# A change to a kernel

A Trainium2 kernel in raw Bass. Each change is traced through the code before it is run; then its result is given, and at the end why.

## The inputs

From the reference program:

~~~python
kernel_name = 'mk_conv_attn_hybrid_d2_conv_nchw256_r2_5fb6e2'
~~~

The reference program's inputs, by name, type and shape:

~~~text
x: float32 [8, 128, 32, 32]
L0_conv_bn_gamma: float32 [128]
L0_conv_bn_beta: float32 [128]
L0_conv_bn_mean: float32 [128]
L0_conv_bn_var: float32 [128]
L0_conv_dw_w: float32 [128]
L0_conv_pw_w: float32 [384, 128]
L0_conv_out_w: float32 [128, 128]
L0_conv_out_b: float32 [128]
L1_attn_w_qkv: float32 [384, 128]
L1_attn_w_proj: float32 [128, 128]
L1_attn_qn_w: float32 [2]
L1_attn_kn_w: float32 [2]
L1_ffn_Wr: float32 [128, 8]
L1_ffn_br: float32 [8]
L1_ffn_W1: float32 [8, 128, 128]
L1_ffn_b1: float32 [8, 128]
L1_ffn_g1: float32 [8, 128]
L1_ffn_be1: float32 [8, 128]
L1_ffn_m1: float32 [8, 128]
L1_ffn_v1: float32 [8, 128]
L1_ffn_W2: float32 [8, 128, 128]
L1_ffn_b2: float32 [8, 128]
L1_ffn_g2: float32 [8, 128]
L1_ffn_be2: float32 [8, 128]
L1_ffn_m2: float32 [8, 128]
L1_ffn_v2: float32 [8, 128]
L1_ffn_Wo: float32 [8, 128, 128]
L1_ffn_bo: float32 [8, 128]
~~~

## The kernel

This version passes the check below. Parts that the changes do not touch are left out, as marked.

~~~python
from contextlib import ExitStack
import concourse.bass as bass
from concourse import mybir
F32 = mybir.dt.float32
BF16 = mybir.dt.bfloat16
I32 = mybir.dt.int32
ACT = mybir.ActivationFunctionType
ALU = mybir.AluOpType
AX_X = mybir.AxisListType.X
ds = bass.ds
P = 128
B = 8
H = W = 32
T = H * W
HALF = T // 2
NT = T // P
NH0 = 4
D0 = P // NH0
NH1 = P // 2
NHB = B * NH1
NE = 8
HG = 4
NG = NHB // HG
BN_EPS0 = 1e-5
LN_EPS = 1e-5
RMS_EPS = 1e-6
BN_EPS = 1e-3
# ... lines 28 to 31 left out
INC = 16
QS = 256
STEPS = T // QS
SUB = 8
TURN = 2 * STEPS * SUB
GK = W
# ... lines 38 to 67 left out
HR = P // HG
# ... lines 69 to 92 left out
VC = HALF // NT
# ... lines 94 to 116 left out
PARAMS = ["L1_ffn_b1", "L1_ffn_g1", "L1_ffn_be1", "L1_ffn_m1", "L1_ffn_v1",
          "L1_ffn_b2", "L1_ffn_g2", "L1_ffn_be2", "L1_ffn_m2", "L1_ffn_v2"]
VECTORS = ["L0_conv_bn_gamma", "L0_conv_bn_beta", "L0_conv_bn_mean", "L0_conv_bn_var",
           "L0_conv_dw_w", "L0_conv_out_b"]
NPR = NE * len(PARAMS) + len(VECTORS)
def hybrid_kernel(nc, a, out):
    x_v = a["x"].rearrange("b c h w -> c b (h w)")
# ... lines 124 to 130 left out
    with ExitStack() as ctx:
        def sb(name, shape, dt=F32):
            return ctx.enter_context(nc.sbuf_tensor(name, shape, dt))
        def sem(name):
            return ctx.enter_context(nc.semaphore(name))
        X = sb("X", [P, B, T])
        WT = sb("WT", [P, 8 * P])
        ident = sb("ident", [P, P])
        mean_w = sb("mean_w", [P, P])
        causal = sb("causal", [P, P])
        PT = sb("PT", [P, NPR])
# ... lines 142 to 150 left out
        class Cut:
            def __init__(self, at=0):
                self.at = at
            def __call__(self, shape, dt=F32):
# ... lines 155 to 165 left out
                names = [f"d{i}" for i in range(len(shape))]
                if len(shape) > 1:
                    ap = ap.rearrange("p (" + " ".join(names) + ") -> p " + " ".join(names),
                                      **dict(zip(names[1:], shape[1:])))
# ... lines 170 to 176 stand in the diff
        parts[0:2] = [cut([6, T], BF16) for _ in range(2)]
        rest0 = [cut([T]) for _ in range(2)]
        cut = Cut()
        E0 = [cut([NT, NH0, QS]) for _ in range(2)]
        K1, K2 = [[cut([NH0, T], BF16) for _ in range(2)] for _ in range(2)]
        Q1, Q2 = [[cut([NH0, HALF], BF16) for _ in range(2)] for _ in range(2)]
        V0 = [cut([T]) for _ in range(2)]
        RS = [cut([NH0, QS], BF16) for _ in range(2)]
        sums = cut([QS])
        rec = cut([QS])
        rec_rest = cut([QS])
        rec_parts = cut([3, QS], BF16)
        maxima = cut([2, NH0, GK], BF16)
        spread = cut([NT, P], BF16)
        window = cut([2 * GK - RB])
        identb = cut([P], BF16)
        cut = Cut()
        V1 = [cut([NT, VW])]
        Qs, Ks = [[cut([T], BF16) for _ in range(2)] for _ in range(2)]
# ... lines 196 to 199 left out
        staged = [cut([HALF]) for _ in range(STAGED)]
# ... lines 201 to 219 left out
        cut = Cut(64 * 1024)
        xc0, sq0 = [cut([T]) for _ in range(2)]
        cut = Cut(80 * 1024)
# ... lines 223 to 225 left out
        cut = Cut(104 * 1024)
# ... lines 227 to 230 left out
        cut = Cut(in_p)
        wB = cut([NE, T])
        h1 = [cut([HALF]) for _ in range(2)]
        cut = Cut(in_h)
        bias_w, wT = [cut([T]) for _ in range(2)]
        cut = Cut()
        h2_first = [cut([HALF]) for _ in range(10)]
        cut = Cut(in_v)
        h2_first += [cut([HALF]) for _ in range(6)]
        cut = Cut(in_pl)
        pieces = [cut([KP, HALF]) for _ in range(PIECES // 2)]
        W2, Wo = [cut([NE, P]) for _ in range(2)]
        cut = Cut()
        pieces += [cut([KP, HALF]) for _ in range(PIECES // 2)]
        cut = Cut(in_c_late)
        h2w = [cut([HALF]) for _ in range(2)]
        res = [cut([HALF]) for _ in range(2)]
# ... lines 248 to 250 left out
        h2 = [cut([HALF]) for _ in range(2)]
        ps = ctx.enter_context(nc.psum_tensor("ps", [P, 8 * HALF], F32))
        def bank(k, n=1):
            return ps[:, k * HALF:(k + n) * HALF]
        c_scale0, c_bias0, c_wq, c_ck, c_t = 0, 1, 2, 4, 6
        c_A1, c_B1, c_A2, c_B2, c_sd = 8, 16, 24, 32, 40
        def cv(c, n=1):
            return CV[:, c:c + n]
        def param(name):
            if name in PARAMS:
                k = NE * PARAMS.index(name)
                return PT[:, k:k + NE]
            k = NE * len(PARAMS) + VECTORS.index(name)
            return PT[:, k:k + 1]
        def wt(what):
            k, n = {"q0": (0, P), "k0": (P, P), "v0": (2 * P, P), "out": (3 * P, P),
# ... lines 267 to 273 stand in the diff
        a_bn, a_mm, a_hi, a_rest, a_lo = [sem(n) for n in ("a_bn", "a_mm", "a_hi", "a_rest", "a_lo")]
        a_stored = [sem(f"a_stored_{k}") for k in range(3)]
        k_loaded = [sem("k_loaded_even"), sem("k_loaded_odd")]
        raw_k_loaded = [sem("raw_k_loaded_even"), sem("raw_k_loaded_odd")]
        raw_q_loaded = [sem("raw_q_loaded_low"), sem("raw_q_loaded_high")]
# ... lines 279 to 281 left out
        b_raw, b_max, b_moved, b_guard = [sem(n) for n in ("b_raw_scores", "b_max", "b_max_turned", "b_guard")]
# ... lines 283 to 303 left out
        f_mm, f_dve, f_exp, f_set = [sem(n) for n in ("f_mm", "f_dve", "f_exp", "f_set")]
        f_gate = sem("f_gate_stored")
        f_wb = [sem(f"f_wb_loaded_{e}") for e in range(NE)]
        f_biased = sem("f_biased")
# ... lines 308 to 317 stand in the diff
        E_LOADS = 4
        MASKS = [sum(j == t for j, t in units) for units in QUADS]
        D_LOADS = 2 * HG
        def wait(eng, s, v):
            if isinstance(v, int) and v <= 0:
                return
            eng.wait_ge(s, v)
        def turns(eng, body, drained):
            for i in range(B // 2):
                body(i, range(TURN))
            for k in range(TAIL + 1):
                body(B // 2, range(k, k + 1))
                drained(k)
        def in_range(i, k, lag):
            if not isinstance(i, int):
# ... lines 333 to 338 stand in the diff
                return
            eng.wait_ge(rs_loaded[st % 2], i * (STEPS * RS_LOADS * INC) + (st // 2 + 1) * (RS_LOADS * INC))
        class Steps:
            def __init__(self, s, names):
                self.s, self.names = s, names
            def after(self, eng, i, name):
                wait(eng, self.s, i * len(self.names) + self.names.index(name) + 1)
# ... lines 346 to 376 left out
        def half(ap, th):
            return ap[:, th * HALF:(th + 1) * HALF]
        def flat(ap):
            return ap.rearrange("p n t -> p (n t)")
        def rows(dram, n, r, k):
            return dram[r:r + k, n, :, :, :].rearrange("r a h t -> (a h) r t")
# ... lines 383 to 399 stand in the diff
                sp.wait_ge(a_lo, b * 2 + 2)
                sp.dma_start(parts0[b].rearrange("k p t -> p k t"), parts[b % 3]).then_inc(a_stored[b % 3], INC)
            def load_k_part(b, par, tile, r, kind, loaded):
                src = parts0[ds(b, 1), kind].rearrange("o (n i) t -> i (o n) t", n=NH0)
                sp.dma_start(tile[par][D0 * r:D0 * (r + 1), :, :], src).then_inc(loaded[par], INC)
            def load_raw_k(b, par):
                for r, tile in enumerate((K1, K2)):
                    load_k_part(b, par, tile, r, 3, raw_k_loaded)
            def load_rest_k(b, par):
                for tile, r, kind in ((K1, 1, 4), (K1, 2, 3), (K2, 0, 5), (K2, 2, 4)):
# ... lines 410 to 413 left out
            def load_q_part(b, th, tile, r, kind, loaded):
                src = parts0[ds(b, 1), kind, :, th * HALF:(th + 1) * HALF].rearrange("o (n i) t -> i (o n) t", n=NH0)
                sp.dma_start(tile[th][D0 * r:D0 * (r + 1), :, :], src).then_inc(loaded[th], INC)
            def load_raw_q(b, th):
                for r in range(2):
                    load_q_part(b, th, Q1, r, 0, raw_q_loaded)
            def load_rest_q(b, th):
                for tile, r, kind in ((Q1, 2, 1), (Q2, 2, 1), (Q2, 1, 2), (Q2, 0, 0)):
                    load_q_part(b, th, tile, r, kind, q_loaded)
            def load_q(b, th):
                load_raw_q(b, th)
# ... lines 425 to 427 left out
            def feed(i, last=False):
                for st in range(2 * STEPS):
                    g = i * (2 * STEPS) + st
                    par, q = st // STEPS, st % STEPS
                    b, sub = i * 2 + par, i * TURN + par * (TURN // 2)
                    if not (last and par == 1) and q == 1:
                        sp.wait_ge(b_qk, sub * 2 + 2 * SUB * (STEPS // 2))
                        load_q(b + 1, 0)
                    for r, part_made in enumerate((b_rhi, b_rmid, b_rlo)):
                        sp.wait_ge(part_made, g + 1)
                        for n in range(NH0):
                            sp.dma_start(RS[st % 2][GK * r:GK * (r + 1), n, :], rec_parts[GK * n:GK * (n + 1), r, :])\
                                .then_inc(rs_loaded[st % 2], INC)
                    if not (last and par == 1) and q == 2:
                        sp.wait_ge(b_qk, sub * 2 + TURN)
                        load_q(b + 1, 1)
                    first_image = isinstance(i, int) and i == 0 and par == 0
                    if q == 0 and not first_image and not (last and par == 1):
                        sp.wait_ge(b_qk, sub * 2)
# ... lines 447 to 462 stand in the diff
            load_k(1, 1)
            for i in range(B // 2):
                feed(i, last=i == B // 2 - 1)
            def store_stacks(n):
                for d in range(2):
                    q, k, r = hi_plane(d), hi_plane(2 + d), 6 * d
                    sp.dma_start(rows(qstack, n, r, 3), planes[:, q:q + 1, :].to_broadcast([P, 3, HALF]))\
                        .then_inc(c_stored, INC)
                    sp.dma_start(rows(qstack, n, r + 3, 2), planes[:, q + 1:q + 2, :].to_broadcast([P, 2, HALF]))\
# ... lines 472 to 503 left out
            for what, first, count in (("hi", 0, 3), ("mid", 3, 2)):
                for d in range(2):
                    C0A.after(sp, 0, f"{what}{d}")
                    plane = hi_plane(d) + (what == "mid")
                    sp.dma_start(rows(qstack, 0, 6 * d + first, count),
                                 planes0[:, plane:plane + 1, :].to_broadcast([P, count, HALF])).then_inc(c_stored, INC)
# ... lines 510 to 557 left out
            for e in range(NE):
                sp.dma_start(wB[:, e, :], gate[e:e + 1, :].to_broadcast([P, T])).then_inc(f_wb[e], INC)
# ... lines 560 to 575 left out
        def _(pool):
            pool.memset(ident[:, :], 0.0).then_inc(ident_set, 1)
# ... lines 578 to 616 left out
            def pool_b(i, only=None):
                for par in range(2) if only is None else [only]:
# ... lines 619 to 622 left out
                    else:
                        wait(pool, rs_loaded[1], i * (RS_LOADS * INC))
# ... lines 625 to 629 left out
            def pool_c0():
                def squares(k):
                    C0A.after(pool, 0, f"s{2 * k + 1}")
                    pool.tensor_tensor(xn0_h[k], xn0_h[k], spare0, ALU.add).then_inc(c0_pool, 1)
# ... lines 634 to 660 left out
            def pool_root(steps, n, p, t_sem, first, v, y, t):
                first()
                for j in (1, 2, 3):
# ... lines 664 to 669 left out
                    pool.tensor_scalar(t, t, -0.5, 1.5, ALU.mult, ALU.add).then_inc(t_sem, 1)
# ... lines 671 to 674 left out
            def pool_c(n):
# ... lines 676 to 681 left out
                for j, last in enumerate(("ssq", "ssk")):
# ... lines 683 to 687 left out
                    pool.tensor_tensor(xn_h[j], xn_h[j], scratch[j], ALU.add).then_inc(c_pool, 1)
# ... lines 689 to 691 left out
                for k, to in enumerate((spare, xn_h[1])):
                    pool.tensor_tensor(to, nrm[k], nrm[2 + k], ALU.mult).then_inc(c_pool, 1)
                CG.after(pool, m, "p1")
                pool.tensor_tensor(spare, spare, xn_h[1], ALU.add).then_inc(c_pool, 1)
# ... lines 696 to 705 left out
                if n + 1 < B:
                    pool_c(n + 1)
                if n:
                    pool_e(n - 1)
# ... lines 710 to 723 stand in the diff
            act.activation(wt("out"), w[:, 3 * P:4 * P], ACT.Copy).then_inc(w_copied, 1)
# ... lines 725 to 732 stand in the diff
                for k in range(2):
                    act.wait_ge(a_mm, b * 3 + k + 1)
                    act.activation(parts[par][:, 3 * k, :], bank(2 * k, 2), ACT.Copy).then_inc(a_hi, 1)
                act.wait_ge(a_mm, b * 3 + 3)
# ... lines 737 to 742 left out
            def act_b(i, subs):
                for k in subs:
                    K = i * TURN + k
                    if k % SUB == L_OUT % SUB and in_range(i, k, L_OUT):
                        g0 = (k - L_OUT) // SUB
                        act.wait_ge(b_pv, i * TURN + (g0 + 1) * SUB)
                        act.activation(Yall[:, ds(i * 2 + g0 // STEPS, 1), (g0 % STEPS) * QS:(g0 % STEPS + 1) * QS]
                                       .rearrange("p o t -> p (o t)"), bank(6)[:, 0:QS], ACT.Copy).then_inc(b_out, 1)
                    if k % NH0 == 0 and in_range(i, k, L_MOVE):
                        c = (k - L_MOVE) % TURN
                        q = c // SUB % STEPS
                        at = (q % 2) * QS + c // NH0 % 2 * P
                        act.wait_ge(b_moved, i * (TURN // NH0) + k // NH0)
# ... lines 756 to 758 left out
                    if k % SUB == 2 and in_range(i, k, L_SUM + SUB):
                        g = i * (2 * STEPS) + (k - L_SUM - SUB) // SUB
                        act.wait_ge(b_sum, g * SUB + SUB)
                        wait(act, b_rec, g)
                        act.activation(sums, bank(7)[:, 0:QS], ACT.Copy).then_inc(b_summed, 1)
                    if k % SUB == 3 and in_range(i, k, L_SUM + SUB + 1):
                        st = (k - L_SUM - SUB - 1) // SUB
                        act.wait_ge(b_rec, i * (2 * STEPS) + st + 1)
# ... lines 767 to 772 left out
                    if in_range(i, k, L_EXP):
# ... lines 774 to 777 left out
                        for hp in range(2):
                            act.wait_ge(b_qk, K * 2 + (hp + 1 - 2 * L_EXP))
                            wait(act, b_pv, K + (1 - L_EXP - 2 * SUB))
                            act.activation(E0[c // SUB % 2][:, c % SUB, 2 * hp:2 * hp + 2, :].rearrange("p n q -> p (n q)"),
                                           bank(2 + hp), ACT.Exp, scale=SCALE0).then_inc(b_exp, 1)
            def act_c0(k):
# ... lines 784 to 800 left out
                elif k == 9:
                    for j in range(2):
                        C0D.after(act, 0, f"v{'qk'[j]}")
                        act.activation(xn0_h[j], xn0_h[j], ACT.Sqrt).then_inc(c0_act, 1)
                    C0P.after(act, 0, "va")
                    act.activation(dev0, variances(bank(2), 0, NT), ACT.Sqrt, bias=eps_c[:, 0:1]).then_inc(c0_act, 1)
                elif k == 12:
                    for j, to in enumerate((spare0, sq0_h[0])):
                        C0D.after(act, 0, f"n{j}")
                        act.activation(to, nrm0[j], ACT.Abs, scale=cv(c_ck + j)).then_inc(c0_act, 1)
# ... lines 811 to 836 left out
            for f in range(NG * NC):
                act.wait_ge(d_qk, f + 1)
                wait(act, d_pv, (BPC * f + BPC - 1 - RING) // HG + 1)
                at = f % PRING * CW
                act.activation(PR1[:, at:at + CW], bank(BPC * (f % 2), BPC), ACT.Exp).then_inc(d_exp, 1)
            def relu1(p, k):
# ... lines 843 to 849 left out
                wait(act, g_h2, n - 1)
                act.activation(h1[k % 2], x, ACT.Relu, bias=cv(c_B1 + e), scale=cv(c_A1 + e)).then_inc(g_r1, 1)
            def relu2(p, k, to):
                n, e = p * (2 * NE) + k, k % NE
                act.wait_ge(g_h2, n + 1)
                act.activation(to, bank(2 + k % 2), ACT.Relu, bias=cv(c_B2 + e), scale=cv(c_A2 + e)).then_inc(g_r2, 1)
# ... lines 856 to 868 left out
                    if n - 1 >= 2 * NE + 2:
                        act.wait_ge(g_w, n - 2)
                    relu2((n - 1) // (2 * NE), k, h2[k % 2])
# ... lines 872 to 883 stand in the diff
                    pe.wait_ge(a_bn, b + 1)
                    for k, w in enumerate(("q0", "k0")):
                        wait(pe, a_rest, b * 2 + (k - 1))
# ... lines 887 to 897 stand in the diff
            pe.wait_ge(a_rest, B * 2)
            pe.wait_ge(b_const, 14)
            def sums_of(i, k, K):
                if in_range(i, k, L_SUM):
                    c = (k - L_SUM) % TURN
                    kb, sl = c % SUB, c // SUB % 2
                    if kb == 0:
                        wait(pe, b_summed, i * (2 * STEPS) + (k - L_SUM) // SUB)
                    pe.wait_ge(b_exp, K * 2 + (2 - 2 * L_SUM))
                    for n in range(NH0):
                        mm = pe.matmul(bank(7)[GK * n:GK * (n + 1), 0:QS],
                                       window[:, GK - RB - RB * kb:2 * GK - RB - RB * kb], E0[sl][:, kb, n, :],
                                       start=kb == 0, stop=kb == SUB - 1, skip_group_check=True)
                    mm.then_inc(b_sum, 1)
            def pe_b(i, subs):
                for k in subs:
                    K = i * TURN + k
                    if k % NH0 == 0 and in_range(i, k, L_MOVE):
                        pe.wait_ge(b_max, K)
                        wait(pe, b_guard, i * (TURN // NH0) + (k // NH0 - 1))
                        wait(pe, b_exp, K * 2 + (-1 - 2 * L_EXP))
                        for n in range(NH0):
# ... lines 920 to 938 stand in the diff
                        if in_range(i, k, L_EXP):
                            c = (k - L_EXP) % TURN
                            par, q, kb = c // (TURN // 2), c // SUB % STEPS, c % SUB
                            at = (q % 2) * QS
                            if k % NH0 == 0 and hp == 0 and in_range(i, k, L_MOVE):
                                wait(pe, b_guard, i * (TURN // NH0) + k // NH0)
                            if kb == 0 and hp == 0:
                                pe.wait_ge(b_guard, (i * (TURN // SUB) + ((k - L_EXP) // SUB + 1)) * (SUB // NH0))
                            if c % (TURN // 2) == 0 and hp == 0:
                                pe.wait_ge(k_loaded[par], ((K - L_EXP) // TURN + 1) * (K_LOADS * INC))
                            if c % (2 * SUB) == 0 and hp == 0:
                                pe.wait_ge(q_loaded[q // 2], ((K - L_EXP) // (TURN // 2) + 1) * (Q_LOADS * INC))
                            wait(pe, b_exp, K * 2 + (hp - 1 - 2 * L_EXP))
                            for n in (2 * hp, 2 * hp + 1):
                                o = bank(2 + hp)[:, (n % 2) * QS:(n % 2 + 1) * QS]
                                pe.matmul(o, K1[par][0:3 * D0, n, kb * P:(kb + 1) * P],
                                          Q1[q // 2][0:3 * D0, n, at:at + QS], start=True, stop=False)
                                mm = pe.matmul(o, K2[par][:, n, kb * P:(kb + 1) * P],
                                               Q2[q // 2][:, n, at:at + QS], start=False, stop=True)
                            mm.then_inc(b_qk, 1)
                        if in_range(i, k, L_NORM):
                            c = (k - L_NORM) % TURN
                            if c % SUB == 0 and hp == 0:
                                wait_moved(pe, i, (k - L_NORM) // SUB)
                            wait(pe, b_norm, K * 2 + (hp - 1 - 2 * L_NORM))
# ... lines 964 to 968 left out
                    if in_range(i, k, L_PV):
                        c = (k - L_PV) % TURN
                        par, kb, sl = c // (TURN // 2), c % SUB, c // SUB % 2
                        if c % (TURN // 2) == 0:
                            wait(pe, v_loaded[par], (i + (k - L_PV) // TURN) * INC)
                        if kb == 0:
                            wait(pe, b_out, i * (2 * STEPS) + (k - L_PV) // SUB)
                        pe.wait_ge(b_norm, K * 2 + (2 - 2 * L_PV))
                        for n in range(NH0):
                            v = kb * P + D0 * n
                            mm = pe.matmul(bank(6)[D0 * n:D0 * (n + 1), 0:QS], V0[par][:, v:v + D0], E0[sl][:, kb, n, :],
                                           start=kb == 0, stop=kb == SUB - 1, skip_group_check=True)
                        mm.then_inc(b_pv, 1)
            def columns(ap, th):
                return ap[:, th * HALF:(th + 1) * HALF]
            def variance(squares, blocks, o, t_sem):
                for t in blocks:
                    mm = pe.matmul(o[:, t * VC:(t + 1) * VC], squares[:, t * P:(t + 1) * P], mean_w[:, 0:VC],
                                   start=True, stop=True)
                mm.then_inc(t_sem, 1)
            def variance_by_head(squares, o, t_sem):
                for th in range(2):
                    mm = pe.matmul(o[NH1 * th:NH1 * (th + 1), :], mean_w[:, 0:NH1], columns(squares, th),
                                   start=True, stop=True)
                mm.then_inc(t_sem, 1)
            def project(n, th, o, t_sem):
                pe.matmul(o, wt("out"), columns(Yall[:, n, :], th), start=True, stop=True).then_inc(t_sem, 1)
            def mean_of(n, th, o, t_sem):
                pe.matmul(o, mean_w[:, :], columns(X[:, n, :], th), start=True, stop=True).then_inc(t_sem, 1)
            def queries_keys(centred, k, o, t_sem):
                for th in range(2):
                    mm = pe.matmul(o[NH1 * th:NH1 * (th + 1), :], wt("qk1")[:, NH1 * k:NH1 * (k + 1)],
                                   columns(centred, th),
                                   start=True, stop=True)
                mm.then_inc(t_sem, 1)
            def values_of(centred, th, o, t_sem):
                for t in range(NT // 2):
                    at = th * HALF + t * P
                    mm = pe.matmul(o[:, t * P:(t + 1) * P], centred[:, at:at + P], wt("v1"), start=True, stop=True)
                mm.then_inc(t_sem, 1)
            def pe_c0(k):
                if k == 1:
                    pe.wait_ge(b_max, SUB * NSTEP)
# ... lines 1012 to 1062 left out
            def pe_e(n, name, o):
# ... lines 1064 to 1079 left out
                elif n + 1 < B:
                    ED.after(pe, n, "Y1")
                    for half_at in range(2):
                        mm = pe.matmul(o[GK * half_at:GK * (half_at + 1), :], Wr[:, :], columns(Yall[:, n, :], half_at),
                                       start=True, stop=True)
                    mm.then_inc(e_pe, 1)
                else:
# ... lines 1087 to 1092 left out
                    for t in range(NT):
                        mm = pe.matmul(o[:, t * NE:(t + 1) * NE], Yall[:, n, t * P:(t + 1) * P], Wr[:, 0:NE],
                                       start=False, stop=t == NT - 1, skip_group_check=True)
                    mm.then_inc(e_pe, 1)
# ... lines 1097 to 1102 left out
            def scores1(f):
# ... lines 1104 to 1107 left out
                wait(pe, d_exp, f - 1)
                at = BPC * (f % 2)
                banks = [(k % BPC, k // HG, k % HG) for k in range(BPC * c, BPC * c + BPC)]
                for r in range(max(len(runs(QUADS[q])) for _, q, _ in banks)):
                    for k, q, h in banks:
                        if r < len(runs(QUADS[q])):
                            s, j, t, n = runs(QUADS[q])[r]
                            mm = pe.matmul(bank(at + k)[:, s * P:(s + n) * P],
                                           Ks[par][HR * h:HR * h + QROWS, j * P:(j + 1) * P],
                                           Qs[par][HR * h:HR * h + QROWS, t * P:(t + n) * P], start=True, stop=True)
                mm.then_inc(d_qk, 1)
# ... lines 1119 to 1133 left out
            def values1(g, q):
# ... lines 1135 to 1139 left out
                if q == 0:
# ... lines 1141 to 1144 left out
                    wait(pe, d_ev, g - 1)
# ... lines 1146 to 1148 left out
                for s, j, t, k in runs(QUADS[q]):
                    high = t >= NT // 2
                    o = bank(6 + g % 2)[:, (t - high * NT // 2) * P:(t + k - high * NT // 2) * P]
                    for h in range(HG):
                        v = VE * (gi * HG + h) + (0 if high else VE // 2)
                        m = min(HR, VW - v) if g < 2 else VE
                        mm = pe.matmul(o[HR * h:HR * h + m, :], V1[n % 2][:, j, v:v + m],
                                       PR1[:, at[h] + s * P:at[h] + (s + k) * P],
                                       start=q == 0, stop=(q, t + k) == (NQ - 1, NT), skip_group_check=True)
                mm.then_inc(d_pv, 1)
            def between(g, slot):
# ... lines 1160 to 1163 left out
                wait(pe, d_ev, g)
# ... lines 1165 to 1198 left out
            def first(p, k):
                wait(pe, g_r1, p * (2 * NE) + k - 1)
                pe.matmul(bank(k % 2), W1[:, k % NE, :], half(Yall[:, ORDER[p], :], k // NE), start=True, stop=True)\
                    .then_inc(g_h1, 1)
            def second(p, k):
                n = p * (2 * NE) + k
                pe.wait_ge(g_r1, n + 1)
                wait(pe, g_r2, n - 1)
# ... lines 1207 to 1213 left out
            for name in TAIL_ORDER:
# ... lines 1215 to 1220 left out
                elif name == "tr":
                    pe.wait_ge(f_dve, 6)
                    for t in range(NT):
                        mm = pe.transpose(bank(6, 2)[0:NE, t * P:(t + 1) * P], lw[:, t, :], ident[:, :])
                    mm.then_inc(f_mm, 1)
                elif name == "bias":
                    pe.wait_ge(f_dve, 7)
                    for th in range(2):
                        mm = pe.matmul(bank(4 + th), bo[:, :], wT[0:NE, th * HALF:(th + 1) * HALF], start=True, stop=True)
                    mm.then_inc(f_mm, 1)
# ... lines 1231 to 1250 left out
                second(B - 1, k - 1)
                third(B - 1, k - 2)
            second(B - 1, 2 * NE - 1)
            third(B - 1, 2 * NE - 2)
# ... lines 1255 to 1308 stand in the diff
                            e = E0[c // SUB % 2][:, c % SUB, 2 * hp:2 * hp + 2, :].rearrange("p n q -> p (n q)")
                            dve.wait_ge(b_spread, K * 2 + (hp + 1 - 2 * L_NORM))
                            dve.tensor_tensor(e, e, bank(4 + hp), ALU.mult).then_inc(b_norm, 1)
                    if k % SUB == 2 and in_range(i, k, L_SUM + SUB):
                        g = i * (2 * STEPS) + (k - L_SUM - SUB) // SUB
                        dve.wait_ge(b_summed, g + 1)
                        wait(dve, b_rrest, g)
                        dve.reciprocal(rec, sums).then_inc(b_rec, 1)
                    if k % SUB == 3 and in_range(i, k, L_SUM + SUB + 1):
                        g = i * (2 * STEPS) + (k - L_SUM - SUB - 1) // SUB
                        dve.wait_ge(b_rhi, g + 1)
                        wait(dve, b_rlo, g)
# ... lines 1321 to 1323 left out
            def residual(n, th, o, t_sem):
                x = columns(X[:, n, :], th)
                dve.scalar_tensor_tensor(x, o, param("L0_conv_out_b"), x, ALU.add, ALU.add).then_inc(t_sem, 1)
            def dve_c0(k):
# ... lines 1328 to 1331 left out
                elif k == 3:
                    for th in range(2):
                        C0P.after(dve, 0, f"m{th}")
                        dve.tensor_tensor(xc0_h[th], columns(X[:, 0, :], th), bank(th), ALU.subtract).then_inc(c0_dve, 1)
                elif k == 6:
                    C0P.after(dve, 0, "vb")
                    dve.tensor_scalar(nrm0[4], bank(0), LN_EPS, RMS_EPS, ALU.add, ALU.mult).then_inc(c0_dve, 1)
                elif k == 9:
                    C0D.after(dve, 0, "eb")
                    for j in range(2):
                        C0G.after(dve, 0, f"ss{j}")
                        dve.scalar_tensor_tensor(xn0_h[j], xn0_h[j], 0.5, nrm0[4], ALU.mult, ALU.add).then_inc(c0_dve, 1)
                elif k == 11:
                    for j in range(2):
                        C0A.after(dve, 0, f"rsd{j}")
                        dve.reciprocal(xn0_h[j], xn0_h[j]).then_inc(c0_dve, 1)
# ... lines 1348 to 1355 left out
                elif k == 13:
                    C0D.after(dve, 0, "p1")
                    dve.tensor_tensor(xn0_h[0], xn0_h[0], xn0_h[1], ALU.add).then_inc(c0_dve, 1)
                    C0A.after(dve, 0, "ab1")
                    dve.tensor_tensor(spare0, spare0, sq0_h[0], ALU.add).then_inc(c0_dve, 1)
                    C0D.after(dve, 0, "bound")
                    dve.scalar_tensor_tensor(nrm0[4], xn0_h[0], GUARD, spare0, ALU.add, ALU.min).then_inc(c0_dve, 1)
# ... lines 1363 to 1368 left out
                elif k == 15:
                    C0A.after(dve, 0, "sd")
                    dve.reciprocal(dev0, dev0).then_inc(c0_dve, 1)
# ... lines 1372 to 1376 left out
            def root_first(steps, n, name, t_sem, v, y):
                steps.after(dve, n, name)
                dve.tensor_scalar(y.bitcast(I32), v.bitcast(I32), -0.5, MAGIC, ALU.mult, ALU.add).then_inc(t_sem, 1)
            def root_round(steps, n, p, j, t_sem, v, y, t):
# ... lines 1381 to 1385 left out
                dve.scalar_tensor_tensor(y, t, 1.5, y, ALU.add, ALU.mult).then_inc(t_sem, 1)
# ... lines 1387 to 1389 left out
            def dve_c(n, name, o):
                m = n - 1
                CP.after(dve, m, name)
                if name in ("m0", "m1"):
# ... lines 1394 to 1396 left out
                    dve.tensor_tensor(xc_h[th], columns(X[:, n, :], th), o, ALU.subtract).then_inc(c_dve, 1)
                elif name in ("q0", "q1", "k0", "k1"):
                    dve.tensor_copy(nrm[("q0", "q1", "k0", "k1").index(name)], o).then_inc(c_dve, 1)
                elif name == "vb":
                    dve.tensor_scalar(nrm[4], o, LN_EPS, RMS_EPS, ALU.add, ALU.mult).then_inc(c_dve, 1)
# ... lines 1402 to 1415 left out
            def dve_c_window(n, gi):
# ... lines 1417 to 1422 left out
                def begun(j):
# ... lines 1424 to 1426 left out
                    dve.scalar_tensor_tensor(xn_h[j], xn_h[j], 0.5, nrm[4], ALU.mult, ALU.add).then_inc(c_dve, 1)
# ... lines 1428 to 1442 left out
                elif gi == 8:
# ... lines 1444 to 1448 left out
                    dve.tensor_scalar(xn_h[0], xn_h[0], cv(c_ck), None, ALU.mult).then_inc(c_dve, 1)
                    CD.after(dve, m, "ab")
                    dve.scalar_tensor_tensor(xn_h[0], xn_h[1], cv(c_ck + 1), xn_h[0], ALU.mult, ALU.add).then_inc(c_dve, 1)
# ... lines 1452 to 1458 left out
                elif gi == 10:
                    CG.after(dve, m, "own")
                    dve.scalar_tensor_tensor(nrm[4], spare, GUARD, xn_h[0], ALU.add, ALU.min).then_inc(c_dve, 1)
# ... lines 1462 to 1473 left out
            def dve_e(n, use_name, o):
# ... lines 1475 to 1480 left out
                elif name in ("x0", "x1"):
                    x = columns(X[:, n, :], th)
                    dve.tensor_tensor(x, x, o, ALU.add).then_inc(e_dve, 1)
# ... lines 1484 to 1653 left out
~~~

## The check

Each version is built for the chip and then run in the instruction-level simulator with its race detector on. The run must end, and the outputs must be finite and agree with the reference within bounds. A version can fail by a data race, a semaphore race, a deadlock, NaN or inf, wrong values, a read of memory that it has not written, or a refusal by the build. The simulator fills memory that was never written with NaN and refuses most reads of bytes that still belong to an earlier tile.

## Change 1, to the kernel above

~~~diff
--- before.py
+++ after.py
@@ -170,7 +170,7 @@
                 return ap
         cut = Cut()
         WR = cut([8, P])
-        PRr = cut([P])
+        PRr, PRv = [cut([P]) for _ in range(2)]
         xbn = [cut([T]) for _ in range(2)]
         parts = [None, None, cut([6, T], BF16)]
         cut = Cut(NT * NH0 * QS * 4)
@@ -267,7 +267,8 @@
                     "qk1": (4 * P, 2 * P), "v1": (6 * P, P), "proj": (7 * P, P)}[what]
             return WT[:, k:k + n]
         w_loaded, ffn_w_loaded = sem("w_loaded"), sem("ffn_w_loaded")
-        x_loaded_first, x_loaded_rest = sem("x_loaded_first"), sem("x_loaded_rest")
+        x_loaded = [sem(f"x_loaded_{k}") for k in range(3)]
+        vectors_loaded, params_loaded, rows_loaded = [sem(n) for n in ("vectors_loaded", "params_loaded", "rows_loaded")]
         ident_set, eps_set = sem("ident_set"), sem("eps_set")
         w_turned, w_copied = sem("w_turned"), sem("w_copied")
         param_step, param_sd = sem("param_step"), sem("param_sd")
@@ -308,10 +309,11 @@
         g_h1, g_r1, g_h2, g_r2 = [sem(n) for n in ("g_h1", "g_relu1", "g_h2", "g_relu2")]
         g_w, g_y3, g_res = [sem(n) for n in ("g_weighted", "g_third", "g_res")]
         out_stored = [sem("out_stored_low"), sem("out_stored_high")]
-        W_LOADS = 4 + len(PARAMS) + len(VECTORS) + 3
+        NFP = NE * len(PARAMS)
         FFN_LOADS = 4
         K_LOADS, Q_LOADS, RAW_LOADS = 4, 4, 2
         RAMP = 12
+        AHEAD = 8
         RS_LOADS = 3 * NH0
         NSTEP = B * STEPS
         C_STORES = 13
@@ -333,6 +335,8 @@
                 return True
             return 0 <= i * TURN + k - lag < B // 2 * TURN
         def raw_bank(K):
+            if K < AHEAD:
+                return 6
             return 4 * (K % 2) if K < RAMP else 0
         def wait_moved(eng, i, st):
             if isinstance(i, int) and i * 2 * STEPS + st < 0:
@@ -383,17 +387,18 @@
         block = ctx.enter_context(nc.Block())
         @block.sync
         def _(sp):
-            sp.dma_start(X[:, 0:2, :], x_v[:, 0:2, :]).then_inc(x_loaded_first, INC)
+            sp.dma_start(X[:, 0, :], x_v[:, 0, :]).then_inc(x_loaded[0], INC)
             sp.dma_start(WR[:, 0:3, :], a["L0_conv_pw_w"].rearrange("(k p) c -> p k c", p=P)).then_inc(w_loaded, INC)
             sp.dma_start(WR[:, 3, :], a["L0_conv_out_w"]).then_inc(w_loaded, INC)
             sp.dma_start(WR[:, 4:7, :], a["L1_attn_w_qkv"].rearrange("(k p) c -> p k c", p=P)).then_inc(w_loaded, INC)
             sp.dma_start(WR[:, 7, :], a["L1_attn_w_proj"]).then_inc(w_loaded, INC)
+            sp.dma_start(X[:, 1, :], x_v[:, 1, :]).then_inc(x_loaded[1], INC)
+            sp.dma_start(X[:, 2:B, :], x_v[:, 2:B, :]).then_inc(x_loaded[2], INC)
             for k, name in enumerate(["L1_attn_qn_w", "L1_attn_kn_w"]):
                 sp.dma_start(qkw[:, 2 * k:2 * k + 2],
-                             a[name].rearrange("(o c) -> o c", o=1).to_broadcast([P, 2])).then_inc(w_loaded, INC)
+                             a[name].rearrange("(o c) -> o c", o=1).to_broadcast([P, 2])).then_inc(rows_loaded, INC)
             sp.dma_start(br_b[:, :],
-                         a["L1_ffn_br"].rearrange("(o c) -> o c", o=1).to_broadcast([P, NE])).then_inc(w_loaded, INC)
-            sp.dma_start(X[:, 2:B, :], x_v[:, 2:B, :]).then_inc(x_loaded_rest, INC)
+                         a["L1_ffn_br"].rearrange("(o c) -> o c", o=1).to_broadcast([P, NE])).then_inc(rows_loaded, INC)
             sp.dma_start(Wr[:, 0:NE], a["L1_ffn_Wr"]).then_inc(ffn_w_loaded, INC)
             sp.dma_start(bo[:, :], a["L1_ffn_bo"]).then_inc(ffn_w_loaded, INC)
             def store_parts(b):
@@ -447,16 +452,18 @@
                         load_k(b + 1, 1 - par)
                         sp.wait_ge(b_pv, sub)
                         load_v(b + 1, 1 - par)
-            for b in range(5):
+            for b in range(2):
                 store_parts(b)
             sp.wait_ge(a_stored[0], INC)
             load_raw_k(0, 0)
-            for th in range(2):
-                load_raw_q(0, th)
+            load_raw_q(0, 0)
+            for b in range(2, 6):
+                store_parts(b)
+            load_raw_q(0, 1)
             load_rest_k(0, 0)
             for th in range(2):
                 load_rest_q(0, th)
-            for b in range(5, B):
+            for b in range(6, B):
                 store_parts(b)
             for k in range(3):
                 sp.wait_ge(a_stored[k], len(range(k, B, 3)) * INC)
@@ -710,14 +717,15 @@
             pool_e(B - 1)
         @block.scalar
         def _(act):
+            for k, name in enumerate(VECTORS):
+                act.dma_start(PRv[k:k + 1, :], a[name].rearrange("(o c) -> o c", o=1)).then_inc(vectors_loaded, INC)
             for k, name in enumerate(PARAMS):
-                act.dma_start(PRr[NE * k:NE * (k + 1), :], a[name]).then_inc(w_loaded, INC)
-            for k, name in enumerate(VECTORS):
-                r = NE * len(PARAMS) + k
-                act.dma_start(PRr[r:r + 1, :], a[name].rearrange("(o c) -> o c", o=1)).then_inc(w_loaded, INC)
+                act.dma_start(PRr[NE * k:NE * (k + 1), :], a[name]).then_inc(params_loaded, INC)
             act.wait_ge(eps_set, 4)
             act.activation(eps_c[:, 4:5], eps_c[:, 2:3], ACT.Sqrt)
-            act.wait_ge(w_turned, 1)
+            act.wait_ge(param_step, 2)
+            act.activation(cv(c_sd + 2 * NE), cv(c_sd + 2 * NE), ACT.Sqrt).then_inc(param_sd, 1)
+            act.wait_ge(w_turned, 2)
             w = bank(0, 2)
             act.activation(WT[:, 0:3 * P].rearrange("p (s n i) -> p n s i", s=3, n=NH0),
                            w[:, 0:3 * P].rearrange("p (n s i) -> p n s i", s=3, n=NH0), ACT.Copy).then_inc(w_copied, 1)
@@ -725,8 +733,8 @@
             act.activation(wt("qk1").rearrange("p (s d h) -> p s h d", s=2, d=2),
                            w[:, 4 * P:6 * P].rearrange("p (s h d) -> p s h d", s=2, d=2), ACT.Copy).then_inc(w_copied, 1)
             act.activation(WT[:, 6 * P:8 * P], w[:, 6 * P:8 * P], ACT.Copy).then_inc(w_copied, 1)
-            act.wait_ge(param_step, 3)
-            act.activation(cv(c_sd, 17), cv(c_sd, 17), ACT.Sqrt).then_inc(param_sd, 1)
+            act.wait_ge(param_step, 11)
+            act.activation(cv(c_sd, 2 * NE), cv(c_sd, 2 * NE), ACT.Sqrt).then_inc(param_sd, 1)
             for b in range(B):
                 par = b % 3
                 wait(act, a_stored[par], b // 3 * INC)
@@ -872,12 +880,30 @@
         @block.tensor
         def _(pe):
             pe.wait_ge(ident_set, 4)
-            pe.wait_ge(w_loaded, W_LOADS * INC)
+            pe.wait_ge(vectors_loaded, len(VECTORS) * INC)
+            pe.transpose(bank(7)[:, 0:len(VECTORS)], PRv[0:len(VECTORS), :], ident[0:len(VECTORS), 0:len(VECTORS)])\
+                .then_inc(w_turned, 1)
+            pe.wait_ge(w_loaded, 4 * INC)
             for k in range(8):
                 mm = pe.transpose(ps[:, k * P:(k + 1) * P], WR[:, k, :], ident[:, :])
             mm.then_inc(w_turned, 1)
-            pe.transpose(bank(2)[:, 0:NPR], PRr[0:NPR, :], ident[0:NPR, 0:NPR]).then_inc(w_turned, 1)
+            pe.wait_ge(params_loaded, len(PARAMS) * INC)
+            pe.transpose(bank(6)[:, 0:NFP], PRr[0:NFP, :], ident[0:NFP, 0:NFP]).then_inc(w_turned, 1)
             pe.wait_ge(w_copied, 4)
+            def raw(i, k):
+                K = i * TURN + k
+                par, q, qb = k // (TURN // 2), k // SUB % STEPS, k // NH0 % 2
+                n, th = k % NH0 // 2 * 2, k % 2
+                if k % (TURN // 2) == 0:
+                    pe.wait_ge(raw_k_loaded[par], i * (RAW_LOADS * INC) + RAW_LOADS * INC)
+                if q % 2 == 0 and k % SUB == 0:
+                    pe.wait_ge(raw_q_loaded[q // 2], (i * 2 + (par + 1)) * (RAW_LOADS * INC))
+                wait(pe, b_max, K - 1 if AHEAD <= K < RAMP else K)
+                at = (q % 2) * QS + qb * P
+                for r, keys in enumerate((K1, K2)):
+                    mm = pe.matmul(bank(raw_bank(K) + r), Q1[q // 2][D0 * r:D0 * (r + 1), n + r, at:at + P],
+                                   half(keys[par][D0 * r:D0 * (r + 1), n + r, :], th), start=True, stop=True)
+                mm.then_inc(b_raw, 1)
             def pe_a(i):
                 for par in range(2):
                     b = i * 2 + par
@@ -887,11 +913,15 @@
                         for th in range(2):
                             mm = pe.matmul(bank(2 * k + th), wt(w), half(xbn[par], th), start=True, stop=True)
                         mm.then_inc(a_mm, 1)
+                        if 3 * b + k >= 3 * B - AHEAD:
+                            raw(0, 3 * b + k - (3 * B - AHEAD))
                     wait(pe, a_hi, b * 5 - 2)
                     for t in range(NT):
                         mm = pe.matmul(bank(4, 2)[:, t * P:(t + 1) * P], xbn[par][:, t * P:(t + 1) * P], wt("v0"),
                                        start=True, stop=True)
                     mm.then_inc(a_mm, 1)
+                    if 3 * b + 2 >= 3 * B - AHEAD:
+                        raw(0, 3 * b + 2 - (3 * B - AHEAD))
             for i in range(B // 2):
                 pe_a(i)
             pe.wait_ge(a_hi, B * 5 - 2)
@@ -920,19 +950,8 @@
                             mm = pe.matmul(bank(2)[3 * GK:P, n * P:(n + 1) * P],
                                            maxima[:, (k - L_MOVE) // NH0 % 2, n, :], identb, start=True, stop=True)
                         mm.then_inc(b_moved, 1)
-                    if in_range(i, k, 0):
-                        par, q, qb = k // (TURN // 2), k // SUB % STEPS, k // NH0 % 2
-                        n, th = k % NH0 // 2 * 2, k % 2
-                        if k % (TURN // 2) == 0:
-                            pe.wait_ge(raw_k_loaded[par], i * (RAW_LOADS * INC) + RAW_LOADS * INC)
-                        if q % 2 == 0 and k % SUB == 0:
-                            pe.wait_ge(raw_q_loaded[q // 2], (i * 2 + (par + 1)) * (RAW_LOADS * INC))
-                        wait(pe, b_max, K - 1 if K < RAMP else K)
-                        at = (q % 2) * QS + qb * P
-                        for r, keys in enumerate((K1, K2)):
-                            mm = pe.matmul(bank(raw_bank(K) + r), Q1[q // 2][D0 * r:D0 * (r + 1), n + r, at:at + P],
-                                           half(keys[par][D0 * r:D0 * (r + 1), n + r, :], th), start=True, stop=True)
-                        mm.then_inc(b_raw, 1)
+                    if in_range(i, k, 0) and not (i == 0 and k < AHEAD):
+                        raw(i, k)
                     if k % NH0 == 0:
                         sums_of(i, k, K)
                     for hp in range(2):
@@ -1255,54 +1274,65 @@
             third(B - 1, 2 * NE - 1)
         @block.vector
         def _(dve):
-            dve.wait_ge(w_turned, 2)
-            dve.tensor_copy(PT[:, :], bank(2)[:, 0:NPR]).then_inc(param_step, 1)
-            dve.wait_ge(param_step, 1)
-            dve.tensor_scalar(cv(c_sd, NE), param("L1_ffn_v1"), BN_EPS, None, ALU.add).then_inc(param_step, 1)
-            dve.tensor_scalar(cv(c_sd + NE, NE), param("L1_ffn_v2"), BN_EPS, None, ALU.add)
-            dve.tensor_scalar(cv(c_sd + 2 * NE), param("L0_conv_bn_var"), BN_EPS0, None, ALU.add)\
-                .then_inc(param_step, 1)
-            step = [3]
+            step = [0]
             def chain(ins):
                 step[0] += 1
                 ins.then_inc(param_step, 1)
                 dve.wait_ge(param_step, step[0])
+            dve.wait_ge(w_turned, 1)
+            chain(dve.tensor_copy(PT[:, NFP:NPR], bank(7)[:, 0:len(VECTORS)]))
+            chain(dve.tensor_scalar(cv(c_sd + 2 * NE), param("L0_conv_bn_var"), BN_EPS0, None, ALU.add))
             dve.wait_ge(param_sd, 1)
-            dve.wait_ge(param_step, 3)
-            chain(dve.reciprocal(cv(c_sd, 17), cv(c_sd, 17)))
+            chain(dve.reciprocal(cv(c_sd + 2 * NE), cv(c_sd + 2 * NE)))
             chain(dve.tensor_tensor(cv(c_scale0), param("L0_conv_bn_gamma"), cv(c_sd + 2 * NE), ALU.mult))
             chain(dve.tensor_tensor(cv(c_scale0), cv(c_scale0), param("L0_conv_dw_w"), ALU.mult))
             chain(dve.tensor_tensor(cv(c_bias0), param("L0_conv_bn_beta"), param("L0_conv_dw_w"), ALU.mult))
             chain(dve.tensor_tensor(cv(c_t), param("L0_conv_bn_mean"), cv(c_scale0), ALU.mult))
             chain(dve.tensor_tensor(cv(c_bias0), cv(c_bias0), cv(c_t), ALU.subtract))
+            def raw_maxima(i, k):
+                K = i * TURN + k
+                dve.wait_ge(b_raw, K + 1)
+                wait(dve, b_moved, i * (TURN // NH0) + (k // NH0 - 1))
+                n, y = k % NH0 // 2 * 2, k % 2 * (H // 2)
+                dve.reduce_max(maxima[:, k // NH0 % 2, n:n + 2, y:y + H // 2],
+                               bank(raw_bank(K), 2).rearrange("p (n y x) -> p n y x", n=2, x=GK), AX_X).then_inc(b_max, 1)
             def normalized(b):
                 wait(dve, a_mm, b * 3 - 3)
                 dve.tensor_scalar(xbn[b % 2], X[:, b, :], cv(c_scale0), cv(c_bias0),
                                   ALU.mult, ALU.add).then_inc(a_bn, 1)
-            dve.wait_ge(x_loaded_first, INC)
+            dve.wait_ge(x_loaded[0], INC)
             normalized(0)
+            dve.wait_ge(w_turned, 3)
+            chain(dve.tensor_copy(PT[:, 0:NFP], bank(6)[:, 0:NFP]))
+            dve.tensor_scalar(cv(c_sd, NE), param("L1_ffn_v1"), BN_EPS, None, ALU.add)
+            chain(dve.tensor_scalar(cv(c_sd + NE, NE), param("L1_ffn_v2"), BN_EPS, None, ALU.add))
             for b in range(B):
-                if b + 1 == 2:
-                    dve.wait_ge(x_loaded_rest, INC)
+                if b + 1 in (1, 2):
+                    dve.wait_ge(x_loaded[b + 1], INC)
+                ahead = 3 * b - (3 * B - AHEAD)
+                if ahead >= 1:
+                    raw_maxima(0, ahead - 1)
                 if b + 1 < B:
                     normalized(b + 1)
                 for k in range(2):
+                    if ahead + k >= 0:
+                        raw_maxima(0, ahead + k)
                     dve.wait_ge(a_hi, b * 5 + (k + 1))
                     wait(dve, a_lo, b * 2 + (k - 1))
                     dve.tensor_tensor(rest0[k], bank(2 * k, 2), parts[b % 3][:, 3 * k, :],
                                       ALU.subtract).then_inc(a_rest, 1)
+            raw_maxima(0, AHEAD - 1)
+            dve.wait_ge(param_sd, 2)
+            chain(dve.reciprocal(cv(c_sd, 2 * NE), cv(c_sd, 2 * NE)))
+            dve.wait_ge(rows_loaded, 3 * INC)
             chain(dve.tensor_scalar(cv(c_wq, 2), qkw[:, 0:2], SCALE1, None, ALU.mult))
             chain(dve.scalar_tensor_tensor(cv(c_ck, 2), qkw[:, 2:4], -1.0, qkw[:, 2:4], ALU.mult, ALU.max))
             chain(dve.tensor_scalar(cv(c_ck, 2), cv(c_ck, 2), 2.0 ** 0.5, None, ALU.mult))
             def dve_b(i, subs):
                 for k in subs:
                     K = i * TURN + k
-                    if in_range(i, k, 0):
-                        dve.wait_ge(b_raw, K + 1)
-                        wait(dve, b_moved, i * (TURN // NH0) + (k // NH0 - 1))
-                        n, y = k % NH0 // 2 * 2, k % 2 * (H // 2)
-                        dve.reduce_max(maxima[:, k // NH0 % 2, n:n + 2, y:y + H // 2],
-                                       bank(raw_bank(K), 2).rearrange("p (n y x) -> p n y x", n=2, x=GK), AX_X).then_inc(b_max, 1)
+                    if in_range(i, k, 0) and not (i == 0 and k < AHEAD):
+                        raw_maxima(i, k)
                     if in_range(i, k, L_NORM):
                         c = (k - L_NORM) % TURN
                         for hp in range(2):
~~~

### Trace

1. Diff in order.
- PRv joins PRr in the opening cut.
- x_loaded becomes three semaphores. vectors_loaded, params_loaded and rows_loaded are new.
- W_LOADS goes; NFP = 80 and AHEAD = 8 arrive. raw_bank gives bank 6 for K < 8.
- sync: X arrives in three loads, the rows count on rows_loaded, and part stores and raw loads are reordered.
- scalar: VECTORS go to PRv, PARAMS to PRr. The single Sqrt splits into two, waiting on param_step 2 and 11.
- tensor: a vector transpose into bank 7 and a param transpose into bank 6. raw() becomes a function, called for k = 0..7 inside pe_a.
- vector: the parameter chain splits; raw_maxima is called inside the normalisation loop.

2. Space of the first cut: WR 4096, PRr 512, PRv 512, xbn 8192, parts[2] 12288, in total 25600 bytes. The next cut starts at 8·4·256·4 = 32768, so nothing collides. K1 starts at 65536, after E0, and the second phase-A cut ends at 32768 + 24576 + 8192 = 65536. Early raw loads into K1, K2 and Q1 therefore miss parts and rest0.

3. Loads. w_loaded now gets the four WR loads, and the tensor queue waits `4 * INC`. VECTORS has six names, and `len(VECTORS) * INC` is 96, the full total. rows_loaded gets two qkw loads and one br_b load, and the vector queue waits `3 * INC` before using qkw. Each X image has its own wait: x_loaded[0] before normalized(0), x_loaded[1] before normalized(1), x_loaded[2] before normalized(2). Whether left-out lines still name W_LOADS or the old x semaphores cannot be seen.

4. w_turned: vector transpose makes 1, weights 2, params 3. The vector engine waits 1 before bank 7, scalar waits 2 before banks 0 and 1, and the vector engine waits 3 before bank 6. Each wait matches the transpose it reads. The operands `PRv[0:6, :]` and a 6 by 6 identity are legal shapes for a transpose into PSUM.

5. Does the early raw work read keys before they land? sync stores images 0 and 1, waits `a_stored[0], INC`, then loads raw K and raw Q low. Only q = 0 occurs for k < 8, so only Q1[0] is read. raw(0, 0) waits raw_k_loaded[0] and raw_q_loaded[0] for both loads. The rest loads touch rows 64:96 of Q1 and rows other than 0:32 of K1 and 32:64 of K2, which the raw matmuls do not read.

6. Interleaving of raw and raw_maxima. 3b + k reaches 16 at b = 5, k = 1, so raw 0 and 1 fall in b = 5, raw 2 to 4 in b = 6, raw 5 to 7 in b = 7. Vector side: b = 5 has ahead = -1, so maxima 0 comes at k = 1. b = 6 has ahead = 2: maxima 1, then 2, 3. b = 7 has ahead = 5: maxima 4, 5, 6, and 7 after the loop. raw(0, 1) waits b_max 1, given by maxima 0. At b = 6, k = 1 the tensor queue needs a_rest 12, given at the end of b = 5. This interleaving has no cycle of its own.

7. Banks for raw. K < 8 uses banks 6 and 7 singly buffered, each waiting b_max ≥ K. K = 8 moves to bank 0 with wait 7, and K = 9 to bank 4 with wait 8. Phase A's readers of banks 0 to 5 are covered by `a_hi, B * 5 - 2` and `a_rest, B * 2`. Bank 6 was read by the PT copy, which chain() waits out before later a_bn increments, and raw(0, 0) comes after a_bn 6.

8. Parameter chain, by count. chain() increments param_step and waits for its own number, with `step = [0]`. Before normalized(0):
- copy of PT[:, NFP:NPR]: 1
- add on the conv variance: 2
- reciprocal, after param_sd 1: 3
- c_scale0 from gamma: 4
- c_scale0 times dw_w: 5
- c_bias0 from beta: 6
- c_t: 7
- c_bias0 minus c_t: 8

The first scalar wait, `act.wait_ge(param_step, 2)`, is met at 2, and its Sqrt gives param_sd 1, which releases the reciprocal.

9. After normalized(0): `chain(dve.tensor_copy(PT[:, 0:NFP], ...))` makes 9. The v1 add is a bare instruction with no increment. The v2 add is inside chain and makes 10. The scalar queue waits `act.wait_ge(param_step, 11)`. What makes 11? The next chain call is `chain(dve.reciprocal(cv(c_sd, 2 * NE), ...))`, after `dve.wait_ge(param_sd, 2)`. That second param_sd increment is attached to the Sqrt standing behind the wait for 11.

10. Could another increment supply the missing one? In the old text the count was copy 1, v1 add 2, conv variance add 3, with `step = [3]` following it; there the v1 add did carry an increment and the scalar wait was 3. All increments lay on the vector queue, and chain's exact numbering leaves no room for one from elsewhere. The vector block up to the loop is printed whole. The value stays at 10.

11. Can the vector engine still walk to the reciprocal? In the loop at b = 0, normalized(1) has the wait a_mm 0, which is skipped. At k = 0 it waits `a_hi, b * 5 + (k + 1)`, which is 1. a_hi comes from the scalar loop over b, behind the wait for 11. So scalar waits on vector's eleventh increment and vector waits on scalar's first a_hi. The tensor queue passes a_bn 1, does image 0's products and then waits on a_rest 1 too; sync waits on a_lo. Nothing moves.

12. Weighing. The new PSUM and buffer reuse holds on the printed lines. The wait for 11 against a reachable 10 is certain on every schedule and comes in the first image, before any output. The run is expected to stop with the scalar and vector queues waiting on each other.

Verdict before the run: it deadlocks (chance of passing: 3 in 100).

### Result

The version deadlocked.

~~~text
DeadlockException: Deadlock detected!
simulate(): machine quiescent with 66 timeline(s) still parked — deadlock:
  core 0 I-11294: parked on SemWait { wait: SyncWait { sync_type: semaphore, id: 117, ant_name: Some("a_rest"), wait_mode: sem_ge_imm, wait_value: Some(1), wait_reg: None }, receive_overhead_ns: 29 }
  core 0 I-3062: parked on SemWait { wait: SyncWait { sync_type: semaphore, id: 116, ant_name: Some("a_hi"), wait_mode: sem_ge_imm, wait_value: Some(4), wait_reg: None }, receive_overhead_ns: 35 }
[cut]
~~~

## Trying a fix

Steps 9 to 11 already found this. `a_rest` 1 is the tensor queue's wait at image 1; the `a_hi` 4 waiter is likely in left-out lines. The scalar queue's wait is cut from the message. It must ask for 10, the increment of the v2 add.

~~~diff
--- before.py
+++ after.py
@@ -734,5 +734,5 @@
                            w[:, 4 * P:6 * P].rearrange("p (s h d) -> p s h d", s=2, d=2), ACT.Copy).then_inc(w_copied, 1)
             act.activation(WT[:, 6 * P:8 * P], w[:, 6 * P:8 * P], ACT.Copy).then_inc(w_copied, 1)
-            act.wait_ge(param_step, 11)
+            act.wait_ge(param_step, 10)
             act.activation(cv(c_sd, 2 * NE), cv(c_sd, 2 * NE), ACT.Sqrt).then_inc(param_sd, 1)
             for b in range(B):
~~~

Ten is reached before the loop, so the Sqrt runs and gives `param_sd` 2, and `a_hi` follows. The bare v1 add stands before the v2 add on one queue; the passing version relied on the same order for its bare v2 add. The eleventh increment comes only after `param_sd` 2, so it cannot race with this wait. Remaining risk: left-out users of `param_step` or a fault that the early stop hid in the raw work. Chance of passing: 88 in 100.

The patched version passed the check.

The run confirms that the vector queue reaches 10 before its image loop, and that the check finds no further fault; the patched version was not run on a chip. The patch cures the fault and gives up no overlap and no part of the change. Another place to mend is the bare `L1_ffn_v1` add: put inside `chain`, it would make the wait for 11 reachable. That was not run.

## Why change 1 failed

A wait must not ask for more than the count that its producer reaches before the producer waits, directly or through another queue, for something that comes only after that wait. The vector queue's wait for `param_sd` 1 is no such case, because the Sqrt that gives it stands ahead of the wait for 11; its waits for `a_hi` 1 and `param_sd` 2 are. The rule comes from the code's arithmetic, and the message confirms the stop. Before the change, all three setup increments came ahead of the vector queue's wait for `param_sd` 1, so the scalar queue's wait for 3 was met. A chip would hang too (not run): the Trainium skill's page on debugging hangs names unsatisfiable semaphore waits.

The trace in hindsight. The verdict was right. Steps 8 to 11 decided it, and they hold. Step 3 says too much in writing that each X image has its own wait: images 2 to 7 arrive in one load and share the wait on `x_loaded[2]`. Step 3 left open whether unseen lines still use the removed names; the patched version, which differs only in the wait, settles that as far as the check goes. The bank and raw-interleaving steps, 5 to 7, are likewise borne out only by that pass in the simulator.

To carry over. When a setup sequence that counts on one semaphore is split or reordered, recount every increment in issue order and compare each literal wait on another engine with the count reachable before the producer blocks on anything that comes only after that wait.
